# A change to a kernel

A Trainium2 kernel in Tile. Each change is traced through the code before it is run; then its result is given, and at the end why.

## The inputs

The reference program's inputs, by name, type and shape:

~~~text
x: float32 [625, 512]
src: int32 [20625]
dst: int32 [20625]
edge_type_2: int32 [20625]
L0_gnn_basis1: float32 [30, 512, 512]
L0_gnn_att1: float32 [2, 30]
L0_gnn_gate_w1: float32 [2, 512, 1]
L0_gnn_root1: float32 [512, 512]
L0_gnn_bias1: float32 [512]
L0_gnn_basis2: float32 [30, 512, 512]
L0_gnn_att2: float32 [2, 30]
L0_gnn_gate_w2: float32 [2, 512, 1]
L0_gnn_root2: float32 [512, 512]
L0_gnn_bias2: float32 [512]
L0_mix_W_qkv: float32 [512, 1536]
L0_mix_W_out: float32 [512, 512]
L0_mix_b_out: float32 [512]
L0_ffn_Wr: float32 [512, 8]
L0_ffn_br: float32 [8]
L0_ffn_W1: float32 [8, 512, 512]
L0_ffn_b1: float32 [8, 512]
L0_ffn_W2: float32 [8, 512, 512]
L0_ffn_b2: float32 [8, 512]
L1_gnn_W1: float32 [512, 128]
L1_gnn_b1: float32 [128]
L1_gnn_a1s: float32 [128]
L1_gnn_a1d: float32 [128]
L1_gnn_Wsk1: float32 [512, 128]
L1_gnn_bsk1: float32 [128]
L1_gnn_g1: float32 [128]
L1_gnn_be1: float32 [128]
L1_gnn_Wh1: float32 [16, 128, 512]
L1_gnn_bh1: float32 [16, 512]
L1_gnn_Wh2: float32 [16, 512, 128]
L1_gnn_bh2: float32 [16, 128]
L1_gnn_Wsk2: float32 [128, 1024]
L1_gnn_bsk2: float32 [1024]
L1_gnn_W2: float32 [128, 1024]
L1_gnn_b2: float32 [1024]
L1_gnn_a2s: float32 [1024]
L1_gnn_a2d: float32 [1024]
L1_gnn_g2: float32 [1024]
L1_gnn_be2: float32 [1024]
L1_gnn_Wsk3: float32 [1024, 512]
L1_gnn_bsk3: float32 [512]
L1_gnn_W3: float32 [1024, 512]
L1_gnn_b3: float32 [512]
L1_gnn_a3s: float32 [512]
L1_gnn_a3d: float32 [512]
L1_gnn_g3: float32 [512]
L1_gnn_be3: float32 [512]
L1_mix_Wq: float32 [512, 512]
L1_mix_Wkv: float32 [1024, 512]
L1_ffn_Wg: float32 [512, 8]
L1_ffn_W1: float32 [8, 512, 128]
L1_ffn_b1: float32 [8, 128]
L1_ffn_W2: float32 [8, 128, 512]
L1_ffn_b2: float32 [8, 512]
~~~

## The kernel

This version passes the check below. Parts that the changes do not touch are left out, as marked.

~~~python
from contextlib import ExitStack
import concourse.bass as bass
import concourse.tile as tile
from concourse import mybir
from concourse.masks import make_identity, make_upper_triangular
from concourse._compat import with_exitstack
F32 = mybir.dt.float32
F16 = mybir.dt.float16
BF = mybir.dt.bfloat16
I32 = mybir.dt.int32
AF = mybir.ActivationFunctionType
OP = mybir.AluOpType
AX = mybir.AxisListType
PSUM = bass.MemoryType.PSUM
N = 625
P = 125
NT = 5
D = 512
KD = 4
NE = 165
ODG = 11
NW = 626
PACK = 4096
GROUP = 28
NB = 30
# ... lines 26 to 31 stand in the diff
def cols(t):
    return slice(t * P, (t + 1) * P)
def ks(k):
    return slice(k * 128, (k + 1) * 128)
@with_exitstack
def kernel_body(ctx: ExitStack, tc: tile.TileContext, A, out: bass.AP):
    nc = tc.nc
    const = ctx.enter_context(tc.tile_pool(name="const", bufs=1))
    w8 = ctx.enter_context(tc.tile_pool(name="w8", bufs=4, side="right"))
    small = ctx.enter_context(tc.tile_pool(name="small", bufs=3))
    x = const.tile([P, NT, D], F32, name="x")
    xv = const.tile([P, NT, 4 * 129], F32, name="xn")
    xn = xv[:, :, :D]
    xnT = const.tile([128, KD, N], F32, name="xnT")
    cnt0 = const.tile([P, NT, N], F32, name="cnt0")
    cnt1 = const.tile([P, NT, N], F32, name="cnt1")
    ident = const.tile([128, 128], F32, name="ident")
    make_identity(nc, ident)
    eps5 = const.tile([128, 1], F32, name="eps5")
# ... lines 51 to 57 stand in the diff
        turn[0] += 1
        if scalar_only[0] or turn[0] % 2:
            nc.scalar.copy(dst, src)
        else:
            nc.vector.tensor_copy(dst, src)
    def load_w(src, name="w"):
        k = src.shape[0] // 128
        t = w8.tile([128, k, src.shape[1]], F32, tag="w", name=name)
        nc.sync.dma_start(t, src.rearrange("(k p) m -> p k m", p=128))
        return t
    def load_small(pool, src, name):
        t = pool.tile(list(src.shape), F32, name=name)
        nc.sync.dma_start(t, src)
        return t
    def load_row(pool, src, name, p=P):
        t = pool.tile([p, src.shape[0]], F32, name=name)
        nc.sync.dma_start(t, src.partition_broadcast(p))
        return t
    def load_row_sum(pool, a, b, name):
        t = load_row(pool, a, name)
        u = load_row(pool, b, name + "_b")
        nc.gpsimd.tensor_add(t, t, u)
        return t
    def layernorm(src, width, dst, g=None, be=None, leaky=False, tiles=range(NT)):
        for t in tiles:
            n = (width + BANK - 1) // BANK
            w = width // n
            st = small.tile([P, n, 6], F32, name="ln_st")
            for i in range(n):
                nc.vector.bn_stats(st[:, i, :], src(t)[:, i * w:(i + 1) * w])
            mv = small.tile([P, 2], F32, name="ln_mv")
            nc.vector.bn_aggr(mv, st)
            sd = small.tile([P, 1], F32, name="ln_sd")
            nc.scalar.activation(sd, mv[:, 1:2], AF.Sqrt, bias=eps5[:P])
            rs = small.tile([P, 1], F32, name="ln_rs")
            nc.vector.reciprocal(rs, sd)
            d = dst(t)
            if g is None:
                nc.vector.tensor_scalar(d, src(t), mv[:, 0:1], rs, op0=OP.subtract, op1=OP.mult)
            else:
                nc.vector.scalar_tensor_tensor(d, src(t), mv[:, 0:1], g, op0=OP.subtract, op1=OP.mult)
                nc.vector.scalar_tensor_tensor(d, d, rs, be, op0=OP.mult, op1=OP.add)
            if leaky:
                nc.vector.scalar_tensor_tensor(d, d, 0.2, d, op0=OP.mult, op1=OP.max)
    def transpose_rows(psum, src, dst, t, k0=0):
        n = src.shape[1] // 128
        pt = psum.tile([128, n, 128], F32, name="ps1")
        for k in range(n):
            nc.tensor.transpose(pt[:, k, :P], src[:, ks(k)], ident[:P, :P])
        evac(dst[:, k0:k0 + n, cols(t)], pt[:, :, :P])
    def mm_nodes(ps, pairs):
        m = pairs[0][0].shape[1]
        for lo, hi in ((0, BANK), (BANK, N)):
            for i, (l, r) in enumerate(pairs):
                nc.tensor.matmul(ps[:m, lo:hi], l, r[:, lo:hi], start=(i == 0),
                                 stop=(i == len(pairs) - 1))
    def mm(ps, pairs):
        for i, (l, r) in enumerate(pairs):
            nc.tensor.matmul(ps, l, r, start=(i == 0), stop=(i == len(pairs) - 1))
    def feature_map(ps, dst, pool, p, **kw):
        n = dst.shape[-1]
# ... lines 119 to 121 left out
        nc.vector.scalar_tensor_tensor(dst, ps, 0.0, e[:p, :n], op0=OP.max, op1=OP.add)
    esrc = ctx.enter_context(ExitStack())
    wpool = esrc.enter_context(tc.tile_pool(name="wmix", bufs=1))
    keep = esrc.enter_context(tc.tile_pool(name="keepA", bufs=2))
    featA = esrc.enter_context(tc.tile_pool(name="featA", bufs=1))
    basis_pool = esrc.enter_context(tc.tile_pool(name="basis", bufs=3))
    stage_pool = esrc.enter_context(tc.tile_pool(name="stage", bufs=2))
    rowsA = esrc.enter_context(tc.tile_pool(name="rowsA", bufs=1))
    adj = ExitStack()
    epool = adj.enter_context(tc.tile_pool(name="edges", bufs=1))
    ohp = adj.enter_context(tc.tile_pool(name="onehot", bufs=9))
    dec = adj.enter_context(tc.tile_pool(name="decode", bufs=1))
    aps = adj.enter_context(tc.tile_pool(name="adj_ps", bufs=1, space=PSUM))
    early2 = adj.enter_context(tc.tile_pool(name="ps2a", bufs=1, space=PSUM))
    early1 = adj.enter_context(tc.tile_pool(name="ps1a", bufs=2, space=PSUM))
    mps = adj.enter_context(tc.tile_pool(name="mix_ps", bufs=2, space=PSUM))
    banks = [early2, early1, lambda: mps.tile([128, D], F32, name="mix")]
    def two_banks():
        return banks[0].tile([128, 2 * BANK], F32, name="ps2")
    def one_bank():
        return banks[1].tile([128, BANK], F32, name="ps1")
    def mix_bank():
        return banks[2]()
    edges_i = epool.tile([P, 3, NE], I32, name="edges_i")
    for i, n in enumerate(("dst", "src", "edge_type_2")):
        for p in (slice(0, 112), slice(112, P)):
            nc.sync.dma_start(edges_i[p, (1, 0, 2)[i], :], A[n].rearrange("(p c) -> p c", p=P)[p])
    for p in (slice(0, 112), slice(112, P)):
# ... lines 150 to 161 left out
    nc.gpsimd.iota(iota_i, pattern=[[1, NW]], base=0, channel_multiplier=0)
    iota = epool.tile([P, NW], F16, name="iota")
# ... lines 164 to 193 left out
    def decode_fields(main, tail):
# ... lines 195 to 197 left out
        mx = dec.tile([P, 2], F32, name="vmax")
# ... lines 199 to 203 left out
        for k in range(10):
            part = dec.tile([P, NW], I32, name="part", bufs=3)
            nc.vector.tensor_scalar(part, vi, 2 * k, 3, op0=OP.arith_shift_right, op1=OP.bitwise_and)
            nc.scalar.activation((cnt1 if k % 2 else cnt0)[:, k // 2, :], part[:, :N], AF.Copy,
                                 accum_out=sums[:, k:k + 1])
# ... lines 209 to 212 left out
    def not_counts(tot):
        ps = one_bank()
        nc.tensor.matmul(ps[:1, :1], ones, tot, start=True, stop=True)
        flag = const.tile([1, 1], I32, name="flag")
        nc.vector.tensor_scalar(flag, ps[:1, :1], float(P * NE), None, op0=OP.not_equal)
        return flag
    def count_any():
        for t in range(NT):
# ... lines 221 to 223 left out
            while c0 < NE:
# ... lines 225 to 227 left out
                for c in range(c0, c1):
                    od = ohp.tile([P, 128], BF, name="od", bufs=1)
                    nc.vector.tensor_scalar(od, iota[:, :128], dt_[:, c:c + 1], None, op0=OP.is_equal)
                    os_ = ohp.tile([P, NW], BF, name="os")
                    nc.vector.tensor_scalar(os_, iota, edges[:, 0, c:c + 1], edges[:, 2, c:c + 1],
                                            op0=OP.is_equal, op1=OP.mult)
                    nc.tensor.matmul(main, od, os_[:, :BANK], start=c == c0, stop=c == c1 - 1)
                    nc.tensor.matmul(tail, od, os_[:, BANK:], start=c == c0, stop=c == c1 - 1)
                vi = dec.tile([P, NW], I32, name="vi")
                nc.scalar.copy(vi[:, :BANK], main[:P])
                nc.scalar.copy(vi[:, BANK:], tail[:P])
                for dst, op, arg in ((cnt1, OP.arith_shift_right, 12), (cnt0, OP.bitwise_and, PACK - 1)):
                    part = dec.tile([P, NW], I32, name="part", bufs=3)
                    nc.vector.tensor_single_scalar(part, vi, arg, op)
                    if c0 == 0:
                        nc.vector.tensor_copy(dst[:, t, :], part[:, :N])
                    else:
                        nc.vector.tensor_add(dst[:, t, :], dst[:, t, :], part[:, :N])
                c0 = c1
    def mix_bases_1(wpool):
        w = wpool.tile([128, 2, KD * D], F32, name="wmix")
        src = A["L0_gnn_basis1"].rearrange("b (i c) o -> i b c o", c=BROWS)
        acc = [None]
        def step(q):
# ... lines 252 to 254 left out
            bt = basis_pool.tile([128, KD, D], F32, name="basis")
            for j in range(4):
                nc.sync.dma_start(bt[:k, j, :], src[i0 + j, b0:b0 + n])
# ... lines 258 to 262 left out
            if g == 1:
                sg = stage_pool.tile([128, D], F32, name="stage")
                nc.scalar.copy(sg, acc[0])
                for j in range(4):
                    k, p0 = (i0 + j) // 16, 8 * ((i0 + j) % 16)
                    nc.gpsimd.dma_start(w[p0:p0 + 8, :, k * D:(k + 1) * D], sg[32 * j:32 * j + 16, :])
        return w, [lambda q=q: step(q) for q in range(32)]
    def mix_bases_2(wpool):
        w = wpool.tile([128, 2, KD * D], F32, name="wmix")
        for b in range(NB):
            bt = basis_pool.tile([128, KD, D], F32, name="basis")
            nc.sync.dma_start(bt, A["L0_gnn_basis2"][b].rearrange("(k p) o -> p k o", p=128))
            bf = bt.rearrange("p k o -> p (k o)")
            for r in range(2):
# ... lines 277 to 279 left out
                else:
                    nc.vector.scalar_tensor_tensor(w[:, r, :], bf, c, w[:, r, :], op0=OP.mult, op1=OP.add)
        return w
    def nodes_tile(pool, name):
        return pool.tile([P, NT, D], F32, tag="a", name=name)
# ... lines 285 to 288 left out
    def key_value_sums(kvb, kphi, v, p):
        ps = one_bank()
        mm(ps[:, :129], [(kphi[:, t, ks(p)], v[:, t, 129 * p:129 * p + 129]) for t in range(NT)])
        for j in range(2):
            h = slice(64 * j, 64 * j + 64)
            nc.vector.tensor_copy(kvb[h, p, h], ps[h, h])
            nc.vector.tensor_copy(kvb[h, p, 128 + j:129 + j], ps[h, 128:129])
    def mixed_values(r, z, qT, kvb, t, times=None):
        ps = two_banks()
        for p in range(4):
            c = BANK * (p // 2) + 130 * (p % 2)
            mm(ps[:P, c:c + 130], [(qT[:, p, cols(t)], kvb[:, p, :])])
# ... lines 301 to 304 left out
        if times:
            nc.vector.tensor_scalar_mul(z, z, times)
        for b in range(2):
            nc.vector.tensor_mul(r[:, 256 * b:256 * b + 256].rearrange("p (i j e) -> p i j e", i=2, j=2),
                                 o[:, b, :, :128].rearrange("p i (j e) -> p i j e", e=64),
                                 z4[:, b, :, :, None].to_broadcast([P, 2, 2, 64]))
# ... lines 311 to 317 stand in the diff
        mm(ps[:P], [(xnT[:, k, cols(t)], wk[:, k, :]) for k in range(KD)])
        feature_map(ps[:P], kphi[:, t, :D], dec, P, tag="part", bufs=3)
    def value(t):
        ps = one_bank()
        mm(ps[:P], [(xnT[:, k, cols(t)], wv[:, k, :]) for k in range(KD)])
        d = ones_column(v[:, t, :])
        nc.scalar.copy(d[:, :, :128], ps[:P].rearrange("p (a b) -> p a b", b=128))
        nc.gpsimd.memset(d[:, :, 128:129], 1.0)
    def query(m):
        ps = two_banks()
        mm_nodes(ps, [(wq[:, k, ks(m)], xnT[:, k, :]) for k in range(KD)])
# ... lines 329 to 336 left out
    for n in BGROUPS:
        k = BROWS * n
        pick = rowsA.tile([NB, 128], F32, name="att_pick")
        nc.vector.tensor_copy(pick[:, :k].rearrange("p (b c) -> p b c", b=n),
                              ident[:NB, b0:b0 + n, None].to_broadcast([NB, n, BROWS]))
        ps = one_bank()
        nc.tensor.matmul(ps[:k, :2], pick[:, :k], attT, start=True, stop=True)
        mask = rowsA.tile([128, BROWS], F32, name="att_mask", bufs=2)
        nc.vector.tensor_reduce(mask[:k], ident[:k, :k].rearrange("p (b c) -> p c b", b=n), AX.X, OP.add)
# ... lines 346 to 349 left out
        att1.append(a)
        b0 += n
    gwp = []
    for i in range(2):
# ... lines 354 to 356 left out
        gwp.append(g)
    strips = rowsA.tile([128, 2], F32, name="strips")
    nc.vector.tensor_reduce(strips, ident.rearrange("p (k c) -> p c k", k=4)[:, 0:2, :], AX.X, OP.add)
    wm1, steps = mix_bases_1(wpool)
    def mix(n=1):
        for step in steps[:n]:
            step()
# ... lines 364 to 368 left out
    layernorm(lambda t: x[:, t, :], D, lambda t: xn[:, t, :])
    count_group(2)
    for t in range(NT):
        transpose_rows(early1, xn[:, t, :], xnT, t)
    for g in range(2, NE // ODG):
# ... lines 374 to 382 left out
        for _ in range(0 if g == 2 else 2 if g in (5, 8) else 1):
# ... lines 384 to 386 left out
    for p in range(4):
        key_value_sums(kvb, kphi, v, p)
        mix(p % 2)
    flag = not_counts(tot)
    in_order.__exit__(None, None, None)
    again = nc.values_load(flag, min_val=0, max_val=1)
    with tc.If(again > 0):
        count_any()
    adj.close()
# ... lines 396 to 401 stand in the diff
    in_order = tc.manual_schedule(engines={mybir.EngineType.PE})
    in_order.__enter__()
    bias1 = load_row(tmpA, A["L0_gnn_bias1"], "bias1")
    root2 = load_w(A["L0_gnn_root2"], "root2")
    wout = load_w(A["L0_mix_W_out"], "wout")
    def gate_sums(psg, layer, t):
        ps = one_bank()
        for k in range(KD):
            nc.tensor.matmul(ps[32 * k:32 * k + 32, :P], gwp[layer - 1][:, k, :], xnT[:, k, cols(t)],
# ... lines 411 to 413 left out
        return lambda: mm(psg[:P, 2 * t:2 * t + 2], [(g, strips)])
# ... lines 415 to 418 left out
    def aggregated(layer, gate, between=lambda: None):
        yT = []
        for r, cnt in ((0, cnt0), (1, cnt1)):
            gx = nodes_tile(act, f"gx{layer}_{r}")
            for t in range(NT):
                nc.scalar.activation(gx[:, t, :], xn[:, t, :], AF.Copy, scale=gate[:, t, r:r + 1])
            y = keep.tile([128, KD, N], F32, tag="a", name=f"yT{layer}_{r}")
            for m in range(KD):
                ps = two_banks()
                mm_nodes(ps, [(gx[:, t, ks(m)], cnt[:, t, :]) for t in range(NT)])
                evac(y[:, m, :], ps[:, :N])
                between()
            yT.append(y)
        return yT
    def dense(ps, pairs, first, last):
        for i, (l, r) in enumerate(pairs):
            nc.tensor.matmul(ps[:P], l, r, start=first and i == 0, stop=last and i == len(pairs) - 1)
    def relation_pairs(yT, wm, t):
        return [(yT[r][:, k, cols(t)], wm[:, r, k * D:(k + 1) * D]) for r in range(2) for k in range(KD)]
    psg = one_bank()
    waiting = None
    for t in range(NT):
        late = gate_sums(psg, 1, t)
        if waiting:
            waiting()
        waiting = late
# ... lines 445 to 448 left out
    waiting = None
    for t in range(NT):
        r = attn[:, t, :]
        z = small.tile([P, 8], F32, name="z")
        mixed_values(r, z, qT, kvb, t)
        if waiting:
            waiting()
        waiting = lambda r=r, t=t: transpose_rows(ps1, r, qT, t)
# ... lines 457 to 461 left out
    for n in ("L0_gnn_bias2", "L0_mix_b_out"):
        row = stage_pool.tile([128, D], F32, name="stage")
# ... lines 464 to 467 left out
    psg = one_bank()
    sums = []
    for t in range(NT):
        ps = one_bank()
        dense(ps, [(xnT[:, k, cols(t)], root[:, k, :]) for k in range(KD)], True, False)
        if t:
            transpose_rows(ps1, xn[:, t - 1, :], xnT, t - 1)
        dense(ps, relation_pairs(yT1, wm1, t), False, True)
        with tc.high_priority(offset=400):
            nc.vector.tensor_add(xn[:, t, :], ps[:P], bias1)
            nc.scalar.activation(xn[:, t, :], xn[:, t, :], AF.Relu)
        if sums:
            sums.pop()()
        if t:
            sums.append(gate_sums(psg, 2, t - 1))
    def own_pairs(t):
        return ([(xnT[:, k, cols(t)], root2[:, k, :]) for k in range(KD)]
                + [(attnT[:, k, cols(t)], wout[:, k, :]) for k in range(KD)])
    begun = {0: one_bank()}
    dense(begun[0], own_pairs(0), True, False)
    transpose_rows(ps1, xn[:, 4, :], xnT, 4)
    begun[1] = one_bank()
# ... lines 490 to 492 left out
    gate = gates_of(psg)
    yT2 = aggregated(2, gate)
    xd = tc.dram_tile([(8 + EXTRA) * 128, D], F32, name="xd")
    yd = tc.dram_tile([(8 + EXTRA) * 128, D], F32, name="yd")
    zero = stage_pool.tile([128, D], F32, name="stage")
# ... lines 498 to 522 stand in the diff
        nc.sync.dma_start(t, w[e].rearrange("(k p) m -> p k m", p=128))
        return t
    def load_expert(i, e):
        pool = w8 if i % 6 < 2 else wexp
# ... lines 527 to 534 stand in the diff
            dense(ps, own_pairs(t), True, False)
        if t > 1:
            routed(t - 2)
        dense(ps, relation_pairs(yT2, wm2, t), False, True)
        with tc.high_priority(offset=400):
            nc.vector.tensor_add(x[:, t, :], x[:, t, :], ps[:P])
            layernorm(lambda t: x[:, t, :], D, lambda t: xn[:, t, :], tiles=[t])
# ... lines 542 to 551 stand in the diff
        for t in range(NT):
            transpose_rows(ps1, xn[:, t, :], xnT, t)
    def softmax8(pool, ps, bias=None):
        lg = pool.tile([P, NT, 8], F32, name="lg")
        if bias is None:
            nc.vector.tensor_copy(lg, ps)
        else:
            nc.vector.tensor_add(lg, ps, bias)
        mx = pool.tile([P, NT], F32, name="mx")
        nc.vector.tensor_reduce(mx, lg, AX.X, OP.max)
        nc.vector.tensor_sub(lg, lg, mx[:, :, None].to_broadcast([P, NT, 8]))
        nc.scalar.activation(lg, lg, AF.Exp)
        sm = pool.tile([P, NT], F32, name="sm")
        nc.vector.tensor_reduce(sm, lg, AX.X, OP.add)
        nc.vector.reciprocal(sm, sm)
        nc.vector.tensor_mul(lg, lg, sm[:, :, None].to_broadcast([P, NT, 8]))
        return lg
    def router(pool, wr, bias=None):
        ps = one_bank()
        for t in range(NT):
            mm(ps[:P, 8 * t:8 * t + 8], [(xnT[:, k, cols(t)], wr[:, 8 * k:8 * k + 8]) for k in range(KD)])
        return softmax8(pool, ps[:P, :8 * NT].rearrange("p (t e) -> p t e", e=8), bias)
    for t in range(NT):
        nc.gpsimd.tensor_add(cnt0[:, t, :], cnt0[:, t, :], cnt1[:, t, :])
# ... lines 576 to 606 stand in the diff
        nc.vector.tensor_scalar(xe, n_e, 128.0, None, op0=OP.is_gt)
        for k in range(2, EXTRA + 1):
            nc.vector.scalar_tensor_tensor(xe, n_e, 128.0 * k, xe, op0=OP.is_gt, op1=OP.add)
        ends = [rows.tile([P, 8], F32, name=f"ends{i}") for i in range(3)]
        cur = xe
        for i, sh in enumerate((1, 2, 4)):
            nc.vector.tensor_copy(ends[i][:, :sh], cur[:, :sh])
            nc.vector.tensor_add(ends[i][:, sh:], cur[:, sh:], cur[:, :8 - sh])
# ... lines 615 to 621 stand in the diff
        pr = rows.tile([P, NT, 8], F32, name="pr")
        nc.vector.tensor_mul(pr, oh, first[:, None, :].to_broadcast([P, NT, 8]))
        nc.vector.tensor_reduce(lo, pr, AX.X, OP.add)
# ... lines 625 to 634 stand in the diff
                                    blocks[:1, :, None].to_broadcast([1, EXTRA, 8]), OP.is_le)
            eid = rows.tile([1, EXTRA], F32, name="eid")
            nc.vector.tensor_reduce(eid, done, AX.X, OP.add)
            eid_i = rows.tile([1, EXTRA], I32, name="eid_i")
            nc.vector.tensor_scalar(eid_i, eid, 7.0, None, op0=OP.min)
            more = rows.tile([1, 1], I32, name="more")
            nc.vector.tensor_scalar(more, cur[:1, 7:8], float(SURE), None, op0=OP.is_gt)
            nc.vector.tensor_sub(lg, lg, mx[:, :, None].to_broadcast([P, NT, 8]))
            nc.scalar.activation(lg, lg, AF.Exp)
            top = rows.tile([P, NT], F32, name="top")
            nc.vector.tensor_reduce(top, lg, AX.X, OP.add)
            nc.vector.reciprocal(top, top)
            return eid_i, more, top
        scatters = []
        for t in range(NT):
            sc = nc.gpsimd.indirect_dma_start(
                out=xd, out_offset=bass.IndirectOffsetOnAxis(ap=slot[:, t:t + 1], axis=0),
                in_=xn[:, t, :], in_offset=None)
            for other in scatters:
                tc.declare_no_dep(sc.ins, other.ins, reason="no slot is used twice")
# ... lines 655 to 667 stand in the diff
                bias = b1[:, 4 * i:4 * i + 4]
                nc.sync.dma_start(brow, A["L0_ffn_b2"][i].partition_broadcast(128))
            else:
                e = nc.values_load(eid_i[:, i - 8:i - 7], engines=(mybir.EngineType.SP,), min_val=0, max_val=7)
                w1, w2 = load_expert(i, e)
                bias = hp.tile([128, 4], F32, name="b1x")
                nc.sync.dma_start(bias, A["L0_ffn_b1"].rearrange("p (e m) -> p e m", m=4)[:, e, :])
# ... lines 675 to 682 stand in the diff
            for m in range(KD):
                mm(ps[:, m, :], [(w1[:, k, ks(m)], xgT[:, k, :]) for k in range(KD)])
            for m in range(KD):
                if m % 2:
                    nc.scalar.activation(hT[:, m, :], ps[:, m, :], AF.Relu, bias=bias[:, m:m + 1])
                else:
                    nc.vector.tensor_scalar(hT[:, m, :], ps[:, m, :], bias[:, m:m + 1], 0.0, op0=OP.add, op1=OP.max)
            def rest():
                ps = two_banks()
# ... lines 692 to 714 stand in the diff
        rows = st.enter_context(tc.tile_pool(name="rowsC", bufs=1))
        gp = st.enter_context(tc.tile_pool(name="gatC", bufs=2))
# ... lines 717 to 726 stand in the diff
                nc.tensor.transpose(ps[:P, t, :P], s[:, t, 0:1].to_broadcast([P, P]), ident[:P, :P])
            sb = gp.tile([P, NT, P], F32, name="s_src", bufs=1)
            nc.scalar.copy(sb, ps[:P, :NT, :P])
            return sb.rearrange("p t q -> p (t q)")
        class Attention:
            def __init__(self, s):
# ... lines 733 to 740 left out
            def tile(self, t):
                sd = self.s[:, t, 1:2]
                w = gp.tile([P, N], F32, name="gat_w")
                m = small.tile([P, 3], F32, name="gat_m")
                nc.vector.tensor_tensor_reduce(out=w, in0=neg[:, t, :], in1=self.sb, op0=OP.add, op1=OP.max,
                                               scale=1.0, scalar=-3.0e38, accum_out=m[:, 0:1])
                e = gp.tile([P, N], F32, name="gat_e")
                nc.scalar.activation(e, w, AF.Identity, bias=sd, scale=1.0)
                leaky(e)
                nc.vector.tensor_scalar(m[:, 1:2], m[:, 0:1], sd, -1.0, op0=OP.add, op1=OP.mult)
                nc.vector.scalar_tensor_tensor(m[:, 2:3], m[:, 1:2], 0.2, m[:, 1:2], op0=OP.mult, op1=OP.min)
                nc.scalar.activation(e, e, AF.Exp, bias=m[:, 2:3])
                nc.vector.tensor_tensor_reduce(out=w, in0=e, in1=cnt[:, t, :], op0=OP.mult, op1=OP.add,
                                               scale=1.0, scalar=0.0, accum_out=self.den[:, t:t + 1])
                pt = two_banks().rearrange("p (t q) -> p t q", q=128)
                fill()
                for j in range(NT):
                    nc.tensor.transpose(pt[:P, j, :P], w[:, cols(j)], ident[:P, :P])
                evac(self.cT[:, :, cols(t)], pt[:P, :NT, :P])
        fillers = []
        def fill(n=1):
            for f in fillers[:n]:
                f()
# ... lines 764 to 770 stand in the diff
            mm(ps[:P], [(xnT[:, k, cols(t)], w_["k"][:, k, :]) for k in range(KD)])
            feature_map(ps[:P], kphi[:, t, :], mt, P)
        def value(t):
            ps = one_bank()
            mm(ps[:P], [(xnT[:, k, cols(t)], w_["v"][:, k, :]) for k in range(KD)])
            v = xv[:, t, :].rearrange("p (a b) -> p a b", b=129)
            nc.scalar.mul(v[:, :, :128], ps[:P].rearrange("p (a b) -> p a b", b=128), 1.0 / N)
            nc.gpsimd.memset(v[:, :, 128:129], 1.0)
        def query(m):
            ps = two_banks()
            mm_nodes(ps, [(w_["q"][:, k, ks(m)], xnT[:, k, :]) for k in range(KD)])
            feature_map(ps[:, :N], qT[:, m, :], mt, 128)
        def kv(p):
            key_value_sums(kvb, kphi, xv, p)
        def mixed(t):
            z = mt.tile([P, 8], F32, name="z")
# ... lines 787 to 807 stand in the diff
        in_order.__enter__()
        with ExitStack() as s1:
            lp = s1.enter_context(tc.tile_pool(name="gat1", bufs=1))
            hp = s1.enter_context(tc.tile_pool(name="heads", bufs=2))
# ... lines 812 to 820 stand in the diff
                nc.vector.tensor_copy(sc1[:, t, :], ps[:P, 256:258])
                nc.scalar.copy(h1[:, t, :], ps[:P, :128])
                nc.vector.tensor_add(sk1[:, t, :], ps[:P, 128:256], bb1)
            key(0)
            fillers += [lambda: (key(1), key(2)), lambda: key(3), lambda: key(4), lambda: value(0), lambda: value(1)]
            att = Attention(sc1)
            value(2)
            for t in range(NT):
                ps = one_bank()
                mm(ps[:P, :128], [(att.cT[:, j, cols(t)], h1[:, j, :]) for j in range(NT)])
                nc.vector.scalar_tensor_tensor(y1[:, t, :], ps[:P, :128], att.rd[:, t:t + 1], sk1[:, t, :],
                                               op0=OP.mult, op1=OP.add)
            layernorm(lambda t: y1[:, t, :], 128, lambda t: y1[:, t, :], g1, be1)
# ... lines 834 to 837 left out
            for t in range(NT):
                transpose_rows(ps1, y1[:, t, :], y1T[:, None, :], t)
            acc = lp.tile([128, N], F32, name="acc")
            def first_half(h):
                hm = feats_tile(hp, "hm")
                for m in range(KD):
                    ps = two_banks()
                    mm_nodes(ps, [(wh[h // 4][0][:, h % 4, ks(m)], y1T)])
                    b = bh1[:, 4 * h + m:4 * h + m + 1]
                    if m % 2:
                        nc.scalar.activation(hm[:, m, :], ps[:, :N], AF.Relu, bias=b)
                    else:
                        nc.vector.tensor_scalar(hm[:, m, :], ps[:, :N], b, 0.0, op0=OP.add, op1=OP.max)
                return hm
            def second_half(h, hm):
                sg = acc if h == 0 else hp.tile([128, N], F32, name="sg")
                for lo, hi in ((0, BANK), (BANK, N)):
                    ps = one_bank()[:, :hi - lo]
                    mm(ps, [(wh[h // 4][1][:, 4 * (h % 4) + m, :], hm[:, m, lo:hi]) for m in range(KD)])
                    nc.scalar.activation(sg[:, lo:hi], ps, AF.Sigmoid, bias=bh2[:, h:h + 1])
# ... lines 858 to 861 left out
            for h in range(16):
                if h % 4 == 0:
                    wh1 = w8.tile([128, 4, 512], F32, tag="w", name="wh1")
                    nc.sync.dma_start(wh1, A["L1_gnn_Wh1"][h:h + 4].rearrange("h p k -> p h k"))
                    wh2 = w8.tile([128, 16, 128], F32, tag="w", name="wh2")
                    nc.sync.dma_start(wh2, A["L1_gnn_Wh2"].rearrange("h (k p) d -> p (h k) d", p=128)
                                      [:, 4 * h:4 * h + 16, :])
                    wh.append((wh1, wh2))
# ... lines 870 to 875 left out
            nc.vector.scalar_tensor_tensor(y1T, acc, 1.0 / 16.0, y1T, op0=OP.mult, op1=OP.mult)
        with ExitStack() as s2:
            lp = s2.enter_context(tc.tile_pool(name="gat2", bufs=1))
            wl2 = w8.tile([128, 2, 1024], F32, tag="w", name="wl2")
            for i, n in enumerate(("L1_gnn_W2", "L1_gnn_Wsk2")):
                nc.sync.dma_start(wl2[:, i, :], A[n])
            wa2 = rows.tile([128, 2], F32, name="wa2")
            for i, n in enumerate(("L1_gnn_a2s", "L1_gnn_a2d")):
                a2 = gp.tile([128, 1024], F32, name="a_row", bufs=1)
                nc.sync.dma_start(a2, A[n].partition_broadcast(128))
                weight_dot(wa2[:, i:i + 1], wl2[:, 0, :], a2)
# ... lines 887 to 890 left out
            with tc.tile_pool(name="rows2", bufs=1) as rp:
                y2 = rp.tile([P, NT, 1024], F32, name="y2")
                bb2 = load_row(rp, A["L1_gnn_b2"], "bb2")
                bsk2 = gp.tile([128, 1024], F32, name="a_row", bufs=1)
                nc.sync.dma_start(bsk2[:P], A["L1_gnn_bsk2"].partition_broadcast(P))
                nc.gpsimd.tensor_add(bb2, bb2, bsk2[:P])
                ps = one_bank()
                nc.tensor.transpose(ps[:, :16], gb, ident[:16, :16])
# ... lines 899 to 902 left out
                ps = one_bank()
                for t in range(NT):
                    mm(ps[:P, 2 * t:2 * t + 2], [(y1T[:, cols(t)], wa2)])
                nc.vector.tensor_copy(sc2.rearrange("p t i -> p (t i)"), ps[:P, :2 * NT])
                def skip(t):
                    for c in range(2):
                        ps = one_bank()
                        mm(ps[:P], [(y1T[:, cols(t)], wl2[:, 1, c * BANK:(c + 1) * BANK])])
                        o = y2[:, t, c * BANK:(c + 1) * BANK]
                        nc.vector.tensor_add(o, ps[:P], bb2[:, c * BANK:(c + 1) * BANK])
                def nodes_again():
                    for lo, hi in ((0, 3), (3, NT)):
                        ps = one_bank().rearrange("p (t q) -> p t q", q=128)
                        for t in range(lo, hi):
                            nc.tensor.transpose(ps[:P, t - lo, :], y1T[:, cols(t)], ident)
# ... lines 918 to 946 left out
                def columns(t):
                    for c in range(2):
                        pt = one_bank().rearrange("p (k q) -> p k q", q=128)
# ... lines 950 to 990 left out
            logits = one_bank()
# ... lines 992 to 1007 left out
    with ExitStack() as st:
        rows = st.enter_context(tc.tile_pool(name="rowsE", bufs=1))
        hp = st.enter_context(tc.tile_pool(name="hD", bufs=2))
        b1 = load_small(rows, A["L1_ffn_b1"], "fb1")
# ... lines 1012 to 1048 left out
        ps = one_bank()
# ... lines 1050 to 1052 left out
        first = hidden(0)
# ... lines 1054 to 1115 left out
~~~

## The check

Each version is built for the chip and then run in the instruction-level simulator with its race detector on. The run must end, and the outputs must be finite and agree with the reference within bounds. A version can fail by a data race, a semaphore race, a deadlock, NaN or inf, wrong values, a read of memory that it has not written, or a refusal by the build. The simulator fills memory that was never written with NaN and refuses most reads of bytes that still belong to an earlier tile. Tile gives a tile its slot at its first write; tiles of one tag take their slots in the order in which the code first writes them, while other ready work may be reordered; a deadlock over slots is found when the kernel is built.

## Change 1, to the kernel above

~~~diff
--- before.py
+++ after.py
@@ -26,6 +26,7 @@
 BGROUPS = (15, 15)
 BROWS = 8
 EXTRA = 4
+NEAR = 2
 SURE = 2
 BANK = 512
 NEG_BIG = -1.0e30
@@ -51,7 +52,6 @@
     nc.gpsimd.memset(eps5, 1e-5)
     ones = const.tile([P, 1], F32, name="ones")
     nc.gpsimd.memset(ones, 1.0)
-    route = ctx.enter_context(tc.tile_pool(name="route", bufs=1))
     turn = [0]
     scalar_only = [True]
     def evac(dst, src):
@@ -311,7 +311,7 @@
     kphi = keep.tile([P, NT, 516], F32, tag="a", name="kphi")
     v = keep.tile([P, NT, 516], F32, tag="a", name="v")
     qT = featA.tile([128, KD, N], F32, name="qT")
-    kvb = featA.tile([128, 4, 130], F32, name="kvb")
+    kvb = const.tile([128, 4, 130], F32, name="kvb")
     nc.gpsimd.memset(kvb, 0.0)
     def key(t):
         ps = one_bank()
@@ -396,6 +396,7 @@
     ps2 = ctx.enter_context(tc.tile_pool(name="ps2", bufs=2, space=PSUM))
     ps1 = ctx.enter_context(tc.tile_pool(name="ps1", bufs=4, space=PSUM))
     banks[:] = [ps2, ps1, one_bank]
+    lpool = ctx.enter_context(tc.tile_pool(name="late", bufs=1, side="right"))
     wpool2 = esrc.enter_context(tc.tile_pool(name="wmix2", bufs=1))
     act = esrc.enter_context(tc.tile_pool(name="actR", bufs=2))
     tmpA = esrc.enter_context(tc.tile_pool(name="tmpR", bufs=1))
@@ -498,25 +499,25 @@
     nc.gpsimd.memset(zero, 0.0)
     for i in range(8 + EXTRA):
         nc.gpsimd.dma_start(xd[128 * i:128 * i + 128, :], zero)
-    for i in range(8 + SURE, 8 + EXTRA):
+    for i in range(7 + SURE, 8 + EXTRA):
         nc.gpsimd.dma_start(yd[128 * i:128 * i + 128, :], zero)
-    def iota_row(width, step, base, name):
-        ti = route.tile([P, width], I32, name=name + "_i")
+    def iota_row(width, step, base, name, pool=lpool):
+        ti = pool.tile([P, width], I32, name=name + "_i")
         nc.gpsimd.iota(ti, pattern=[[step, width]], base=base, channel_multiplier=0)
-        tf = route.tile([P, width], F32, name=name)
+        tf = pool.tile([P, width], F32, name=name)
         nc.vector.tensor_copy(tf, ti)
         return tf
     down = iota_row(8, -1, 8, "down")
-    first = iota_row(8, 128, 0, "first")
+    first = iota_row(8, 128, -1, "first")
     blocks = iota_row(EXTRA, 1, 0, "blocks")
-    before = route.tile([P, P], F32, name="before")
-    make_upper_triangular(nc, before, val=1.0, diag=False)
-    allp = route.tile([P, P], F32, name="allp")
+    before = lpool.tile([P, P], F32, name="before")
+    make_upper_triangular(nc, before, val=1.0, diag=True)
+    allp = lpool.tile([P, P], F32, name="allp")
     nc.gpsimd.memset(allp, 1.0)
-    wr = load_small(route, A["L0_ffn_Wr"], "wr")
-    b1 = load_small(route, A["L0_ffn_b1"], "b1")
-    br = load_row(route, A["L0_ffn_br"], "br")
-    past = route.tile([P, NT + 1, 8], F32, name="past")
+    wr = load_small(lpool, A["L0_ffn_Wr"], "wr")
+    b1 = load_small(lpool, A["L0_ffn_b1"], "b1")
+    br = load_row(lpool, A["L0_ffn_br"], "br")
+    past = lpool.tile([P, NT + 1, 8], F32, name="past")
     nc.gpsimd.memset(past[:, 0, :], 0.0)
     def expert(w, e, name, pool):
         t = pool.tile([128, KD, D], F32, tag="w", name=name)
@@ -527,8 +528,25 @@
         return expert(A["L0_ffn_W1"], e, "w1e", pool), expert(A["L0_ffn_W2"], e, "w2e", pool)
     weights = [load_expert(0, 0)]
     logits = [one_bank()]
+    lg = lpool.tile([P, NT, 8], F32, name="lg")
+    mx = lpool.tile([P, NT], F32, name="mx")
+    oh = lpool.tile([P, NT, 8], F32, name="oh")
+    pick = lpool.tile([P, NT], F32, name="pick")
     def routed(t):
-        mm(logits[0][:P, 8 * t:8 * t + 8], [(xnT[:, k, cols(t)], wr[:, 8 * k:8 * k + 8]) for k in range(KD)])
+        if t == NT - 1:
+            logits.append(one_bank())
+        mm(logits[-1][:P, 8 * t:8 * t + 8], [(xnT[:, k, cols(t)], wr[:, 8 * k:8 * k + 8]) for k in range(KD)])
+    def chosen(ps, lo, hi):
+        n, ts = hi - lo, slice(lo, hi)
+        nc.vector.tensor_add(lg[:, ts, :], ps[:P, 8 * lo:8 * hi].rearrange("p (t e) -> p t e", e=8),
+                             br[:, None, :].to_broadcast([P, n, 8]))
+        nc.vector.tensor_reduce(mx[:, ts], lg[:, ts, :], AX.X, OP.max)
+        nc.vector.tensor_tensor(oh[:, ts, :], lg[:, ts, :], mx[:, ts, None].to_broadcast([P, n, 8]), OP.is_equal)
+        nc.vector.tensor_mul(oh[:, ts, :], oh[:, ts, :], down[:, None, :].to_broadcast([P, n, 8]))
+        nc.vector.tensor_reduce(pick[:, ts], oh[:, ts, :], AX.X, OP.max)
+        nc.vector.tensor_tensor(oh[:, ts, :], oh[:, ts, :], pick[:, ts, None].to_broadcast([P, n, 8]), OP.is_equal)
+        for t in range(lo, hi):
+            nc.vector.tensor_add(past[:, t + 1, :], past[:, t, :], oh[:, t, :])
     for t in range(NT):
         ps = begun[t] if t in begun else one_bank()
         if t not in begun:
@@ -542,10 +560,24 @@
         if t:
             transpose_rows(ps1, xn[:, t - 1, :], xnT, t - 1)
     routed(NT - 2)
+    chosen(logits[0], 0, NT - 1)
     transpose_rows(ps1, xn[:, NT - 1, :], xnT, NT - 1)
     routed(NT - 1)
+    chosen(logits[1], NT - 1, NT)
     in_order.__exit__(None, None, None)
     esrc.close()
+    lpool2 = ctx.enter_context(tc.tile_pool(name="late2", bufs=1, side="right"))
+    up = iota_row(128, 1, 1, "up", lpool2)
+    row_i = lpool2.tile([128, 1], I32, name="row_i")
+    nc.gpsimd.iota(row_i, pattern=[[0, 1]], base=128 * (7 + SURE), channel_multiplier=1)
+    last_row = lpool2.tile([128, 1], F32, name="last_row")
+    nc.vector.tensor_copy(last_row, row_i)
+    a1 = [load_row(lpool2, A[n], n[-3:], 128) for n in ("L1_gnn_a1s", "L1_gnn_a1d")]
+    bb1 = load_row_sum(lpool2, A["L1_gnn_b1"], A["L1_gnn_bsk1"], "bb1")
+    g1 = load_row(lpool2, A["L1_gnn_g1"], "g1")
+    be1 = load_row(lpool2, A["L1_gnn_be1"], "be1")
+    bh1 = load_small(lpool2, A["L1_gnn_bh1"], "bh1")
+    bh2 = load_small(lpool2, A["L1_gnn_bh2"], "bh2")
     scalar_only[0] = False
     def norm_and_transpose():
         layernorm(lambda t: x[:, t, :], D, lambda t: xn[:, t, :])
@@ -576,31 +608,30 @@
         nc.gpsimd.tensor_add(cnt0[:, t, cols(t)], cnt0[:, t, cols(t)], ident[:P, :P])
         nc.vector.tensor_scalar(cnt1[:, t, :], cnt0[:, t, :], 0.0, NEG_BIG, op0=OP.is_equal, op1=OP.mult)
     cnt, neg = cnt0, cnt1
+    def weight_dot(dst, w, a):
+        junk = lpool2.tile([128, 1024], BF, name="junk")
+        nc.vector.scalar_tensor_tensor(junk[:w.shape[0], :w.shape[1]], w, 1.0, a, op0=OP.mult, op1=OP.mult,
+                                       accum_out=dst)
     with ExitStack() as st:
         rows = st.enter_context(tc.tile_pool(name="rowsB", bufs=1))
         wexp = st.enter_context(tc.tile_pool(name="wexp", bufs=8))
         hp = st.enter_context(tc.tile_pool(name="hB", bufs=3))
         weights += [load_expert(i, i) for i in (1, 2)]
-        lg = rows.tile([P, NT, 8], F32, name="lg")
-        nc.vector.tensor_add(lg, logits[0][:P, :8 * NT].rearrange("p (t e) -> p t e", e=8),
-                             br[:, None, :].to_broadcast([P, NT, 8]))
-        mx = rows.tile([P, NT], F32, name="mx")
-        nc.vector.tensor_reduce(mx, lg, AX.X, OP.max)
-        oh = rows.tile([P, NT, 8], F32, name="oh")
-        nc.vector.tensor_tensor(oh, lg, mx[:, :, None].to_broadcast([P, NT, 8]), OP.is_equal)
-        nc.vector.tensor_mul(oh, oh, down[:, None, :].to_broadcast([P, NT, 8]))
-        pick = rows.tile([P, NT], F32, name="pick")
-        nc.vector.tensor_reduce(pick, oh, AX.X, OP.max)
-        nc.vector.tensor_tensor(oh, oh, pick[:, :, None].to_broadcast([P, NT, 8]), OP.is_equal)
-        for t in range(NT):
-            nc.vector.tensor_add(past[:, t + 1, :], past[:, t, :], oh[:, t, :])
         ps = one_bank()
-        mm(ps[:P, 40:48], [(allp, past[:, NT, :])])
         mm(ps[:P, 0:40], [(before, oh.rearrange("p t e -> p (t e)")),
                           (allp, past[:, :NT, :].rearrange("p t e -> p (t e)"))])
-        n_e = ps[:P, 40:48]
+        pse = one_bank()
+        mm(pse[:P, :8], [(allp, past[:, NT, :])])
+        n_e = pse[:P, :8]
         rk = rows.tile([P, NT, 8], F32, name="rk")
         nc.vector.tensor_mul(rk, oh, ps[:P, 0:40].rearrange("p (t e) -> p t e", e=8))
+        near = []
+        def one_hot(e):
+            sel = hp.tile([128, NT, 128], F32, tag="sel", name="sel", bufs=NEAR)[:P]
+            nc.vector.tensor_tensor(sel, up[:, None, :].to_broadcast([P, NT, 128]),
+                                    rk[:, :, e:e + 1].to_broadcast([P, NT, 128]), OP.is_equal)
+            near.append(sel)
+        one_hot(0)
         rank = rows.tile([P, NT], F32, name="rank")
         nc.vector.tensor_reduce(rank, rk, AX.X, OP.add)
         xe = rows.tile([P, 8], F32, name="xe")
@@ -615,7 +646,7 @@
             cur = ends[i]
         start = rows.tile([P, 8], F32, name="start")
         nc.vector.tensor_sub(start, cur, xe)
-        nc.vector.tensor_scalar(start, start, 128.0, 896.0, op0=OP.mult, op1=OP.add)
+        nc.vector.tensor_scalar(start, start, 128.0, 895.0, op0=OP.mult, op1=OP.add)
         nc.vector.tensor_sub(start, start, first)
         lo = rows.tile([P, NT], F32, name="lo")
         hi = rows.tile([P, NT], F32, name="hi")
@@ -625,10 +656,12 @@
         pr2 = rows.tile([P, NT, 8], F32, name="pr2")
         nc.vector.tensor_mul(pr2, oh, start[:, None, :].to_broadcast([P, NT, 8]))
         nc.vector.tensor_reduce(hi, pr2, AX.X, OP.add)
-        nc.vector.scalar_tensor_tensor(hi, rank, 128.0, hi, op0=OP.is_ge, op1=OP.mult)
+        nc.vector.scalar_tensor_tensor(hi, rank, 128.0, hi, op0=OP.is_gt, op1=OP.mult)
         nc.vector.tensor_add(lo, lo, rank)
         slot = rows.tile([P, NT], I32, name="slot")
         nc.vector.tensor_add(slot, lo, hi)
+        for e in range(1, NEAR):
+            one_hot(e)
         def choices():
             done = rows.tile([1, EXTRA, 8], F32, name="done")
             nc.vector.tensor_tensor(done, cur[:1, None, :].to_broadcast([1, EXTRA, 8]),
@@ -655,13 +688,12 @@
             scatters.append(sc)
         eid_i, more, top = choices()
         def gathered(i):
-            t = hp.tile([128, D], F32, name="xg", bufs=8 + SURE)
+            t = hp.tile([128, D], F32, name="xg", tag="xg", bufs=8 + SURE - NEAR)
             nc.sync.dma_start(t, xd[128 * i:128 * i + 128, :])
             return t
-        xg = [gathered(i) for i in range(8 + SURE)]
+        xg = [None] * NEAR + [gathered(i) for i in range(NEAR, 8 + SURE)]
         weights += [load_expert(i, i) for i in (3, 4, 5)]
         def block(i):
-            src = xg[i] if i < 8 + SURE else gathered(i)
             brow = hp.tile([128, D], F32, name="b2row", bufs=2)
             if i < 8:
                 w1, w2 = weights[i] if i < 6 else load_expert(i, i)
@@ -675,8 +707,13 @@
                 nc.sync.dma_start(brow, A["L0_ffn_b2"][e].partition_broadcast(128))
             xgT = hp.tile([128, KD, 128], F32, name="xgT")
             pt = one_bank().rearrange("p (k q) -> p k q", q=128)
-            for k in range(KD):
-                nc.tensor.transpose(pt[:, k, :], src[:, ks(k)], ident)
+            if i < NEAR:
+                for k in range(KD):
+                    mm(pt[:, k, :], [(xn[:, t, ks(k)], near[i][:, t, :]) for t in range(NT)])
+            else:
+                src = xg[i] if i < 8 + SURE else gathered(i)
+                for k in range(KD):
+                    nc.tensor.transpose(pt[:, k, :], src[:, ks(k)], ident)
             nc.scalar.copy(xgT, pt)
             hT = hp.tile([128, KD, 128], F32, name="hTe")
             ps = one_bank().rearrange("p (k q) -> p k q", q=128)
@@ -692,23 +729,55 @@
                 mm(ps[:, :D], [(hT[:, k, :], w2[:, k, :]) for k in range(KD)])
                 ye = hp.tile([128, D], F32, name="ye")
                 nc.vector.tensor_add(ye, ps[:, :D], brow)
-                (nc.sync if i == 7 + SURE else nc.gpsimd).dma_start(yd[128 * i:128 * i + 128, :], ye)
+                if i == 7 + SURE:
+                    return ye
+                (nc.sync if i > 7 + SURE else nc.gpsimd).dma_start(yd[128 * i:128 * i + 128, :], ye)
             return rest
+        wl1 = []
+        def scores():
+            w = w8.tile([128, KD, 258], F32, tag="w", name="wl1")
+            for i, n in enumerate(("L1_gnn_W1", "L1_gnn_Wsk1")):
+                nc.sync.dma_start(w[:, :, 128 * i:128 * i + 128], A[n].rearrange("(k p) m -> p k m", p=128))
+            for k in range(KD):
+                for i in range(2):
+                    weight_dot(w[:, k, 256 + i:257 + i], w[:, k, :128], a1[i])
+            wl1.append(w)
+        def last_rows():
+            sf = rows.tile([P, NT], F32, name="sf")
+            nc.vector.tensor_add(sf, lo, hi)
+            ps = two_banks().rearrange("p (t q) -> p t q", q=128)
+            for t in range(NT):
+                nc.tensor.transpose(ps[:, t, :P], sf[:, t:t + 1].to_broadcast([P, 128]), ident[:P, :P])
+            sel = hp.tile([128, NT, 128], F32, tag="sel", name="sel_last", bufs=NEAR)[:, :, :P]
+            nc.vector.tensor_scalar(sel, ps[:, :NT, :P], last_row, None, op0=OP.is_equal)
+            return sel
         rest = block(0)
         for i in range(1, 8 + SURE):
+            if i == 4:
+                sel_last = last_rows()
+            if i == 7 + SURE:
+                scores()
             after = block(i)
             rest()
             rest = after
-        rest()
+        ye = rest()
         full = nc.values_load(more, min_val=0, max_val=1)
         with tc.If(full > 0):
             for i in range(8 + SURE, 8 + EXTRA):
                 block(i)()
+        yg = [hp.tile([128, D], F32, tag="xg", name="yg", bufs=8 + SURE - NEAR)[:P] for _ in range(NT)]
         for t in range(NT):
-            yg = hp.tile([P, D], F32, name="yg", bufs=NT)
-            nc.gpsimd.indirect_dma_start(out=yg, out_offset=None, in_=yd,
+            nc.gpsimd.indirect_dma_start(out=yg[t], out_offset=None, in_=yd,
                                          in_offset=bass.IndirectOffsetOnAxis(ap=slot[:, t:t + 1], axis=0))
-            nc.vector.scalar_tensor_tensor(x[:, t, :], yg, top[:, t:t + 1], x[:, t, :], op0=OP.mult, op1=OP.add)
+        for t in range(NT):
+            ps = one_bank()
+            mm(ps[:P], [(sel_last[:, t, :], ye)])
+            nc.vector.scalar_tensor_tensor(x[:, t, :], ps[:P], top[:, t:t + 1], x[:, t, :], op0=OP.mult, op1=OP.add)
+        for t in range(NT):
+            nc.vector.scalar_tensor_tensor(x[:, t, :], yg[t], top[:, t:t + 1], x[:, t, :], op0=OP.mult, op1=OP.add)
+            layernorm(lambda t: x[:, t, :], D, lambda t: xn[:, t, :], tiles=[t])
+            transpose_rows(ps1, xn[:, t, :], xnT, t)
+        wl1 = wl1[0]
     def leaky(v):
         nc.vector.scalar_tensor_tensor(v, v, 0.2, v, op0=OP.mult, op1=OP.max)
     with ExitStack() as st:
@@ -717,10 +786,6 @@
         g1p = st.enter_context(tc.tile_pool(name="gat1C", bufs=1))
         mp = st.enter_context(tc.tile_pool(name="mixC", bufs=1))
         mt = st.enter_context(tc.tile_pool(name="mixCt", bufs=2))
-        def weight_dot(dst, w, a):
-            junk = gp.tile([128, 1024], BF, name="junk", bufs=1)
-            nc.vector.scalar_tensor_tensor(junk[:w.shape[0], :w.shape[1]], w, 1.0, a, op0=OP.mult, op1=OP.mult,
-                                           accum_out=dst)
         def source_row(s):
             ps = two_banks().rearrange("p (t q) -> p t q", q=128)
             for t in range(NT):
@@ -764,7 +829,6 @@
             del fillers[:n]
         kphi = nodes_tile(mp, "kphi1")
         qT = mp.tile([128, KD, N], F32, name="qT1")
-        kvb = mp.tile([128, 4, 130], F32, name="kvb1")
         w_ = {}
         def key(t):
             ps = one_bank()
@@ -787,21 +851,8 @@
             r = mt.tile([128, N], F32, name="fm")[:P, :D]
             mixed_values(r, z, qT, kvb, t, float(N))
             nc.vector.tensor_add(x[:, t, :], x[:, t, :], r)
-        wl1 = w8.tile([128, KD, 258], F32, tag="w", name="wl1")
-        for i, n in enumerate(("L1_gnn_W1", "L1_gnn_Wsk1")):
-            nc.sync.dma_start(wl1[:, :, 128 * i:128 * i + 128], A[n].rearrange("(k p) m -> p k m", p=128))
-        a1 = [load_row(rows, A[n], n[-3:], 128) for n in ("L1_gnn_a1s", "L1_gnn_a1d")]
         w_["k"] = load_w(A["L1_mix_WkvT"][:, 0:512], "wk1")
         w_["v"] = load_w(A["L1_mix_WkvT"][:, 512:1024], "wv1")
-        for k in range(KD):
-            for i in range(2):
-                weight_dot(wl1[:, k, 256 + i:257 + i], wl1[:, k, :128], a1[i])
-        bb1 = load_row_sum(rows, A["L1_gnn_b1"], A["L1_gnn_bsk1"], "bb1")
-        g1 = load_row(rows, A["L1_gnn_g1"], "g1")
-        be1 = load_row(rows, A["L1_gnn_be1"], "be1")
-        bh1 = load_small(rows, A["L1_gnn_bh1"], "bh1")
-        bh2 = load_small(rows, A["L1_gnn_bh2"], "bh2")
-        nc.gpsimd.memset(kvb, 0.0)
         y1 = g1p.tile([P, NT, 128], F32, name="y1")
         y1T = g1p.tile([128, N], F32, name="y1T")
         in_order = tc.manual_schedule(engines={mybir.EngineType.PE})
@@ -812,9 +863,6 @@
             h1 = lp.tile([P, NT, 128], F32, name="h1")
             sk1 = lp.tile([P, NT, 128], F32, name="sk1")
             sc1 = lp.tile([P, NT, 2], F32, name="sc1")
-            for t in range(NT):
-                layernorm(lambda t: x[:, t, :], D, lambda t: xn[:, t, :], tiles=[t])
-                transpose_rows(ps1, xn[:, t, :], xnT, t)
             for t in range(NT):
                 ps = one_bank()
                 mm(ps[:P, :258], [(xnT[:, k, cols(t)], wl1[:, k, :]) for k in range(KD)])
~~~

### Trace

1. Hunks in order.
- `NEAR = 2` added. Pool `route` removed.
- `kvb` moves from `featA` to `const`. SBUF pool `lpool` opens on the right side.
- `yd` zero fill starts at block 9 instead of 10. `first` base becomes -1, `before` includes the diagonal, routing tiles move to `lpool`.
- `lg/mx/oh/pick` move to `lpool`. `routed(4)` takes a second `ps1` tile. `chosen` is added and called twice inside the PE manual schedule.
- `lpool2` opens after `esrc.close()` with `up`, `last_row`, `a1`, `bb1`, `g1`, `be1`, `bh1`, `bh2`, `junk`.
- `n_e` moves to its own bank `pse`. `one_hot` writes tag `sel` (bufs 2). 896 becomes 895, `is_ge` becomes `is_gt`.
- `xg` gets tag `xg`, bufs 8. Blocks 0 and 1 gather by matmul. Block 9 returns `ye` unstored.
- `scores`, `last_rows` added. `yg` shares tag `xg`. Layernorm and transpose move into this scope.
- `kvb1`, its memset, and the later loads are removed.

2. Slot arithmetic. With `diag=True`, `rk` holds the rank 1..n at the chosen expert and 0 elsewhere. `first = 128e - 1`, so `lo = 128e - 1 + rank`. Rank 1 gives 128e and rank 128 gives 128e+127. For rank > 128, `slot = 128e-1 + rank + (128s + 895 - 128e + 1) - ...`: `start = 128s + 895 - first`, so `slot = rank + 128s + 895`. Rank 129, s=0 gives 1024, as the old `128 + 896` did. The slots are unchanged. `rk` is the only printed reader of the product with `before`.

3. Blocks 0 and 1. `up` is 1..128 on P partitions (`iota_row` allocates `[P, width]`). `sel[p,t,j] = (j+1 == rk[p,t,e])`, and zeros never match. `mm(pt[:, k, :], (xn[:, t, ks(k)], near[i][:, t, :]))` contracts over 125 partitions and gives `[128,128]`, feature by slot. Do four groups in one bank clash? Each k group finishes its five matmuls before the next `start`. The Trainium skill, "PSUM — Partial Sum Buffer", says a first matmul clears bits and not data, so finished columns survive. Ranks above 128 still go through `xd`. Empty slots are zero columns, as the zero-filled `xd` gave.

4. Block 9. `yd` rows 1152..1279 are now zeroed and never overwritten, so `yg` is 0 for those tokens. `last_row = 128*9 + p = 1152 + p`. The transpose of `sf[:, t]` broadcast to `[125,128]` gives `ps[q,t,p] = slot[p,t]`, and 5×128 = 640 columns fit two banks with no output crossing column 512. `sel_last[:, t, :]` is `[128,125]`, `ye` is `[128,512]`, output `[125,512]`. Tokens outside block 9 add 0×finite: `ye` comes from zero or real `xd` rows. Each token gets `top*(ps + yg)` with exactly one term non-zero.

5. Slot of `ye`. Pool `hB` has bufs 3 and tag `ye`. Block 9's `ye` is written before `tc.If` and read after it. Inside the If, blocks 10 and 11 write two more `ye` tiles, one after the other. One held plus at most two new is 3 slots, and block 10's is released by its store. No tile waits on the held one.

6. Tag `sel`, two slots. `near[0]`, `near[1]` fill both. `sel_last` is written at i == 4 and needs one free. The readers of `near[0]` are block 0's matmuls, written earlier in the code, so the slot frees. Its two-bank PSUM tile is held only until that vector op.

7. Tag `xg`, eight slots. `gathered(2..9)` is 8 tiles. Each is released by its block's transposes, all before the If. `gathered(10)`, `gathered(11)` inside the If and the five `yg` after it find free slots. Every `yg` read is `[:P]`, the rows the gather writes.

8. `ps1`, four slots, in the layer-2 loop. `logits[0]` is first written at t=2 by `routed(0)`. At t=2 the live tiles are `ps`, `logits[0]` and one transpose tile, with `begun[1]` released by the add at t=1. `chosen(logits[0], 0, 4)` reads columns 0..31, written by `routed(0..2)` in the loop and `routed(3)` after it. `routed(4)` writes `logits[1]` columns 32..39 and `chosen(logits[1], 4, 5)` reads `8*4:8*5`. Only written bytes are read. `past[:, 4]` is written by the first call before the second reads it. Later `ps` and `pse` are two live banks, and `n_e` is read only by `xe` in the printed lines.

9. Tag `w` in `w8`, four slots. `i % 6 < 2` puts experts 0, 1, 6, 7 there, two tiles each. At i == 9, `scores()` runs after `block(8)` and after `rest` of block 7 was written (trip i=8), so slots for `wl1` free. In the If, 10 % 6 = 4 and 11 % 6 = 5 use `wexp`. Afterwards `wl1`, `wk1`, `wv1` are three tiles, the same set as before. `wl1` columns 0..255 come from DMA and 256, 257 from `accum_out` for every k. `wl1 = wl1[0]` rebinds after `scores` has run.

10. `kvb` reuse. It is zeroed once at the first attention. `key_value_sums` writes `kvb[h, p, h]` and `kvb[h, p, 128+j]`, the same elements in both layers, so the off-diagonal zeros persist and layer 1 overwrites all of layer 0's values. In `const` it outlives `esrc.close()`. It is one tile, so Tile orders layer 1's writes after layer 0's reads.

11. Moved layernorm. `xn` is rewritten after the scatters and the block 0/1 matmuls read it, all tracked on one tile. The `x` updates precede each layernorm. `xnT` readers in layer 1 come later in the code. Removed with the old block is only its place in the PE manual schedule.

12. Pool order. `lpool` opens on the right above `w8` and is not in `esrc`. `lpool2` opens above it. Both close with `ctx` in reverse order, before `ps1`, `ps2`, `w8`.

13. Operands. `chosen` and `last_rows` each take one PSUM input on VectorE. New GpSimd work (iota, `bb1` add) is in SBUF. The Trainium skill, "SBUF — State Buffer", gives about 208 KiB usable per partition.

14. Space in the expert phase, bytes per partition. `const`: 10240+10320+10000+25000+2080+about 660 = about 58300. `w8` 32768, `wexp` 65536. `hB`: `xg` 16384, `sel` 5120, `b2row` 4096, `xgT`, `hTe`, `ye` 18432, `b1x` small = about 44100. Before it held `xg` 20480 and `yg` 10240, so it shrank by 9216. `lpool2`: `up` 1024, `a1` 1024, four rows 2048, `junk` 2048, biases about 400 = about 6600. `lpool` about 2500, `rowsB` and `small` about 2000. Total about 211800 against about 208 KiB. Refining the difference: against the passing version this phase changes by -9216 + 2080 + 6600 = about -500, so it does not grow. In layer 1 the moved tiles leave `rows`, `gp`, `mp`, so growth is near 1.5 KiB. In the first phase `route` is gone and `kvb` only moved. The other phase totals depend on left-out lines.

15. Weighing. No printed line gives a certain fault. The possible one is SBUF space, which step 14 finds tight but not larger in the expert phase. The riskiest new access is the read of block 9's `ye` across `tc.If`, closed by `hB` `bufs=3` with two writes inside, and by `range(7 + SURE, 8 + EXTRA)` zeroing the rows that `yg` reads. The forecast is a pass.

Verdict before the run: it passes the check (chance of passing: 72 in 100).

### Result

The version passed the check.

## Why change 1 passed

A near version deadlocked:

~~~text
DeadlockException: Deadlock detected!
Tile wh2_9075 (needed by I-9076, InstDMACopy from kernel.py::915) is waiting for a slot of tag 'w' of pool 'w8' (bufs=4); all of that tag's slots are held by wh1_9073, wk1_8733, wl1_8388, wv1_8735.
Tile b2row_8477 (needed by I-8476, BassTileConditionalBlock from kernel.py::764) is waiting for a slot of tag 'b2row' (without tag= or offset=, a tile's tag is its name) of pool 'hB' (bufs=2); only 1 of that tag's slots is held (by b2row_8407), but this control-flow block can't start until as many are free as its body uses.
If the tiles on a line above must be live at the same time, raise bufs= for their tag or give some of them another tag.
[cut]
~~~

From that version to this one:

~~~diff
--- before.py
+++ after.py
@@ -761,4 +761,5 @@
             rest()
             rest = after
+        ye = rest()
         full = nc.values_load(more, min_val=0, max_val=1)
         with tc.If(full > 0):
@@ -769,5 +770,4 @@
             nc.gpsimd.indirect_dma_start(out=yg[t], out_offset=None, in_=yd,
                                          in_offset=bass.IndirectOffsetOnAxis(ap=slot[:, t:t + 1], axis=0))
-        ye = rest()
         for t in range(NT):
             ps = one_bank()
~~~

The tightest place is the set of tiles held across `with tc.If(full > 0):`. The message states the rule: a control-flow block cannot start until as many slots of a tag are free as its body uses.

`brow` has tag `b2row` with `bufs=2`, and the body runs blocks 10 and 11, which allocate two. Block 9's `brow` is read last by `nc.vector.tensor_add(ye, ps[:, :D], brow)` inside `rest`. With `ye = rest()` ahead of the If, that read comes first and both slots are free. The kernel before the change was protected the same way by its plain `rest()`.

The near version calls `ye = rest()` after the If and after the `yg` gathers. `b2row_8407`, likely block 9's row, is then held by a reader placed behind the block, the block finds one free slot of two, and neither can move. The `wh2_9075` line is likely a consequence: `wl1`, `wk1` and `wv1` are released by matmuls that need `xnT`, which is rewritten after the If.

In the passing version block 9's `ye` does cross the If, but its tag has `bufs=3`: one held, two used by the body. These are builder and simulator results; the chip was not run.

The trace in hindsight. Step 5 decided it in part: it counted `ye` across the If (one held, two inside, three slots) but never counted `b2row`, where the margin is zero and the position of `ye = rest()` matters.

Step 2, "`rk` is the only printed reader of the product with `before`", holds. Its middle expression for `slot` is garbled, but 1024 is right.

Step 14, "shrank by 9216", holds: 30720 before against 16384 + 5120 = 21504 gives 9216. 

Step 14's space sum rested in part on left-out lines. The pass settles the space doubt and the slot counts of steps 6, 7 and 9 for the build.

To carry over. When a change moves work or holds a tile across a `tc.If`, count for every tag the body allocates: where the body uses no more than `bufs` tiles of the tag, other tiles still held at entry plus tiles the body uses must not exceed `bufs`. Include small side tiles such as a bias row captured by a deferred closure.
